# A change to a kernel

A Trainium2 kernel in raw Bass. Each change is traced through the code before it is run; then its result is given, and at the end why.

## The inputs

The reference program's inputs, by name, type and shape:

~~~text
L0_attn_x: float32 [8, 1024, 512]
L0_attn_W1: float32 [512, 3072]
L0_attn_b1: float32 [3072]
L0_attn_W2: float32 [1024, 512]
L0_attn_b2: float32 [512]
L0_attn_init_h: float32 [1024]
L0_ffn_gate_w: float32 [512, 32]
L0_ffn_shared_gate_w: float32 [512, 1024]
L0_ffn_shared_up_w: float32 [512, 1024]
L0_ffn_shared_down_w: float32 [1024, 512]
L0_ffn_routed_gate_w: float32 [32, 512, 1024]
L0_ffn_routed_up_w: float32 [32, 512, 1024]
L0_ffn_routed_down_w: float32 [32, 1024, 512]
~~~

## The kernel

This version passes the check below. Parts that the changes do not touch are left out, as marked.

~~~python
from contextlib import ExitStack
import concourse.bass as bass
from concourse import mybir
ALU = mybir.AluOpType
ACT = mybir.ActivationFunctionType
F32 = mybir.dt.float32
F32R = mybir.dt.float32r
BF16 = mybir.dt.bfloat16
I32 = mybir.dt.int32
U32 = mybir.dt.uint32
AX_X = mybir.AxisListType.X
P = 128
CHUNK = 512
TILES = CHUNK // P
EPS = 1e-5
UNIT = 32
PIECE = 384
SIZES = (8, 10, 12)
class Shapes:
    def __init__(self, x, W1, gate_w, sgw):
# ... lines 21 to 25 left out
        self.E = gate_w.shape[1]
        self.I = sgw.shape[1]
        self.NI = self.I // P
        self.NCH = self.T // CHUNK
# ... lines 30 to 45 left out
    def sem(self, name):
        self.sems.append(self.nc.alloc_semaphore(name))
        return self.sems[-1]
# ... lines 49 to 54 left out
def round_hi(act, hi, raw, done):
    act.activation(hi, raw, ACT.Copy).then_inc(done, 1)
def leave_lo(eng, lo, raw, hi, done):
    eng.tensor_tensor(lo, raw, hi, ALU.subtract).then_inc(done, 1)
def at_least(eng, sem, value):
    if not isinstance(value, int) or value > 0:
        eng.wait_ge(sem, value)
FIRST_PIECE, FIRST_UNIT, FIRST_THIRD, FULL, LAST = range(5)
def shared_sweep(nc, z, x, gate_w, sgw, suw, sdw, xT, xT_dram, xs_dram, ss_dram, onehot, ident, tok_dram,
                 slot, token, plan, b1, b1s, init_h, i0):
    NT, T = z.NT, z.T
    N = NT * z.E
    KD, NI, E, D, I, NCH = z.KD, z.NI, z.E, z.D, z.I, z.NCH
    x_v = x.rearrange("b s d -> (b s) d").rearrange("(c q p) d -> c p q d", q=TILES, p=P)
    xs_v = xs_dram.rearrange("(c q p) d -> c p q d", q=TILES, p=P)
    ss_t = ss_dram.rearrange("(t p) d -> t p d", p=P)
    with ExitStack() as ctx:
        k = Kit(nc, ctx)
        gup = [k.sb(f"gu_{h}", [P, 2, KD, I], F32R) for h in ("hi", "lo")]
        dnp = [k.sb(f"dn_{h}", [P, NI, D], F32R) for h in ("hi", "lo")]
        rt = k.sb("router", [P, KD, 2, E], F32R)
# ... lines 76 to 87 left out
        part("router", [rt[:, :, n, :] for n in range(2)], gate_w.rearrange("(k p) e -> p k e", p=P))
# ... lines 89 to 94 left out
        down_part(TILES - 1)
        x_in = k.sb("x_in", [P, 2, TILES, D])
        xn = k.sb("xn", [P, TILES, D])
        stats = k.sb("stats", [P, TILES, 6])
        mv = k.sb("mv", [P, 2, TILES, 2])
        std = k.sb("std", [P, TILES])
        r0 = k.sb("r0", [P, TILES])
        vr = k.sb("vr", [P, TILES])
        vrr = k.sb("vrr", [P, TILES])
        half = k.sb("half", [P, TILES])
        rstd = k.sb("rstd", [P, 2, TILES])
        rs = k.sb("rs", [P, TILES])
        logits = k.sb("logits", [P, TILES, E])
        top = k.sb("top", [P, TILES, 8])
        topi = k.sb("topi", [P, TILES, 8], U32)
        topf = k.sb("topf", [P, TILES])
        score = k.sb("score", [P, TILES])
        iota_e = k.sb("iota_e", [P, E])
        TB = CHUNK // E
        pieces = [(t, min(t + TB, NT)) for t in range(0, NT, TB)]
        assert len(pieces) <= 4 and N <= TILES * D
        flat = lambda a: a.rearrange("p q d -> p (q d)")[:, 0:N]
        tot = flat(x_in[:, 0]).rearrange("p (e t) -> p e t", e=E)
        incl = flat(x_in[:, 1]).rearrange("p (e t) -> p e t", e=E)
        base = flat(xn[:]).rearrange("p (e t) -> p e t", e=E)
        cand = flat(x_in[:, 0]).rearrange("p (t e) -> p t e", e=E)
        before = k.sb("before", [P, P], BF16)
        ones = k.sb("ones", [P, P], BF16)
        count = k.sb("count", [P, E])
        count_i = k.sb("count_i", [P, E], I32)
        full_i = k.sb("full_i", [P, E], I32)
        last_i = k.sb("last_i", [P, E], I32)
        amount = k.sb("amount", [P, 3, E])
        before_next = k.sb("before_next", [P, 3, E])
        off = k.sb("off", [P, E])
        slot_f = k.sb("slot_f", [P, NT])
# ... lines 131 to 137 stand in the diff
        psY = [k.ps(f"psY{i}", [P, D]) for i in range(2)]
        psT = k.ps("psT", [P, KD, P])
        psL = k.ps("psL", [2 * E, CHUNK])
        by_token = psT[:].rearrange("p k t -> p (k t)")[:, 0:TILES * 2 * E].rearrange("p (q e) -> p q e", q=TILES)
        def turned(c, q):
# ... lines 143 to 154 stand in the diff
        xn_done = k.sem("xn_done")
        xpose_done = k.sem("xpose_done")
        xhi_done = k.sem("xhi_done")
        xlo_done = k.sem("xlo_done")
        logits_mm = k.sem("logits_mm")
        by_expert_done = k.sem("by_expert_done")
        by_token_done = k.sem("by_token_done")
        logits_done = k.sem("logits_done")
        top_done = k.sem("top_done")
        topi_done = k.sem("topi_done")
        topf_done = k.sem("topf_done")
        onehot_done = k.sem("onehot_done")
        score_done = k.sem("score_done")
        xs_done = k.sem("xs_done")
        const_done = k.sem("const_done")
        settled = k.sem("settled1")
        rs_done = k.sem("rs_done")
        sort_const = k.sem("sort_const")
        filled = k.sem("filled")
        small = k.sem("small_loaded")
        piece_mm = k.sem("piece_mm")
        piece_read = k.sem("piece_read")
        sort_step = k.sem("sort_step")
        w_loaded = {key: k.sem(f"w_loaded{n}") for n, key in enumerate(order)}
        w_hi = k.sem("w_hi")
        w_lo = k.sem("w_lo")
        g_mm = k.sem("g_mm")
        u_mm = k.sem("u_mm")
        sg_done = k.sem("sg_done")
        h_done = k.sem("h_done")
        hhi_done = k.sem("hhi_done")
        hlo_done = k.sem("hlo_done")
        y_mm = k.sem("y_mm")
        y_copied = k.sem("y_copied")
        block = ctx.enter_context(nc.Block())
        def chunks(eng, one):
# ... lines 191 to 193 left out
                with eng.Fori(1, NCH // 2 - 1) as it:
                    for j in range(2):
                        one(it * 2 + j, j, it, True, True)
            it = NCH // 2 - 1
            for j in range(2):
                one(it * 2 + j, j, it, j == 0, False)
        def nxt(c, j, it):
            return c + 1, 1 - j, it + j
        def nxt2(c, j, it):
            return c + 2, j, it + 1
        def weights(c, b, split):
            if isinstance(c, int) and c == 0:
                if b % 2 == 0 and b + 2 < NI:
                    split((0, b // 2 + 1))
                    split((1, b // 2 + 1))
                elif b % 2 == 1:
                    split(("down", b // 2))
        @block.sync
        def _(sp):
            def load(c, j, it):
                at_least(sp, xs_stored, (c - 1) * 16)
                sp.dma_start(x_in[:, j], x_v[c]).then_inc(x_loaded[j], 16)
            def store_xT(c, j, it):
                sp.wait_ge(xlo_done, (c + 1) * TILES)
                sp.dma_start(xT_dram[c], xT[j][:].bitcast(F32)).then_inc(xT_stored[j], 16)
            def store_xs(c, j, it):
                sp.wait_ge(xs_done, (c + 1) * TILES)
                sp.dma_start(xs_v[c], x_in[:, j]).then_inc(xs_stored, 16)
            def one(c, j, it, more, more2):
                if more2 and not (isinstance(c, int) and c == 0):
                    load(*nxt2(c, j, it))
                if more:
                    store_xT(*nxt(c, j, it))
                for q in range(TILES):
                    if q == TILES // 2 and more:
# ... lines 229 to 235 stand in the diff
                if n == 1:
                    load(1, 1, 0)
                elif key == (1, TILES - 1):
                    store_xT(0, 0, 0)
                    store_xs(0, 0, 0)
                    if NCH > 2:
                        load(2, 0, 1)
            sp.wait_ge(sort_const, 4)
            for s0, s1 in ((0, P), (P, z.ROWS)):
                sp.dma_start(tok_dram[s0 * P:s1 * P].rearrange("(s p) a -> s (p a)", p=P),
                             fill[0:s1 - s0]).then_inc(filled, 16)
            sp.dma_start(b1s[:], b1.rearrange("(g p) -> p g", p=P),
                         allow_slow_non_contiguous=True).then_inc(small, 16)
            sp.dma_start(i0[:], init_h.rearrange("(g p) -> p g", p=P),
                         allow_slow_non_contiguous=True).then_inc(small, 16)
            chunks(sp, one)
            sp.wait_ge(filled, 32)
            sp.wait_ge(small, 32)
            sp.wait_ge(xs_stored, 16 * NCH)
            for j in range(2):
                sp.wait_ge(xT_stored[j], 16 * (NCH // 2))
                sp.wait_ge(y_stored[j], 16 * (NCH * TILES // 2))
        @block.gpsimd
        def _(pool):
            pool.iota(iota_e[:], [[1, E]], base=0, channel_multiplier=0,
                      allow_small_or_imprecise_dtypes=True).then_inc(const_done, 1)
            pool.memset(eps[:], EPS).then_inc(const_done, 1)
            pool.memset(ident[:], 0.0).then_inc(const_done, 1)
            pool.wait_ge(const_done, 3)
            pool.affine_select(out=ident[:], in_=ident[:], compare_op=ALU.not_equal, fill=1.0, base=0,
                               pattern=[[-1, P]], channel_multiplier=1).then_inc(const_done, 1)
            def prep(c, j, it):
                pool.wait_ge(r0_done, c + 1)
                settle(pool, settled)
                pool.tensor_scalar(vr[:], mv[:, j, :, 1], EPS, None, ALU.add).then_inc(newton, 1)
# ... lines 271 to 281 left out
            def scale(c, j, it):
# ... lines 283 to 289 left out
                for q in range(TILES):
                    pool.tensor_scalar(x_in[:, j, q], x_in[:, j, q], mv[:, j, q, 0:1], rs[:, q:q + 1],
                                       ALU.subtract, ALU.mult).then_inc(xs_done, 1)
            def one(c, j, it, more, more2):
                if more2:
                    prep(*nxt2(c, j, it))
                if more:
                    scale(*nxt(c, j, it))
# ... lines 298 to 302 left out
            pool.wait_ge(sort_const, 4)
            pool.affine_select(out=before[:], in_=before[:], compare_op=ALU.is_gt, fill=0.0, base=0,
                               pattern=[[1, P]], channel_multiplier=-1).then_inc(sort_const, 1)
            prep(1, 1, 0)
            scale(0, 0, 0)
            chunks(pool, one)
        @block.scalar
        def _(act):
            act.wait_ge(const_done, 4)
            def hi(key):
                act.wait_ge(w_loaded[key], 16)
                round_hi(act, parts[key][0][0], parts[key][2], w_hi)
            def roots(c, j, it):
                act.wait_ge(mv_done, (c + 1) * TILES)
                at_least(act, r0_done, c)
                act.activation(std[:], mv[:, j, :, 1], ACT.Sqrt, bias=eps[:, 0:1]).then_inc(std_done, 1)
            def x_hi(c, j, it, q):
                act.wait_ge(xpose_done, c * TILES + q + 1)
                if q == 0:
                    at_least(act, xT_stored[j], it * 16)
                    at_least(act, u_mm, (c - 1) * NI)
                act.activation(xT[j][:, 0, :, q * P:(q + 1) * P], turned(c, q), ACT.Copy).then_inc(xhi_done, 1)
            def scores(c, j, it):
                act.wait_ge(top_done, (c + 1) * TILES)
                at_least(act, rs_done, c)
                act.activation(score[:], top[:, :, 0], ACT.Sigmoid).then_inc(score_done, 1)
            def h_hi(c, b):
                act.wait_ge(h_done, c * NI + b + 1)
                if b == 0:
                    at_least(act, y_mm, c * TILES)
                act.activation(hT[:, 0, b], h[:, b % 2], ACT.Copy).then_inc(hhi_done, 1)
            def one(c, j, it, more, more2):
                for b in range(NI):
                    act.wait_ge(g_mm, c * NI + b + 1)
                    at_least(act, hhi_done, c * NI + b - 1)
                    at_least(act, hlo_done, c * NI + b - 1)
# ... lines 339 to 347 stand in the diff
                for q in range(TILES):
                    act.wait_ge(y_mm, c * TILES + q + 1)
                    at_least(act, y_stored[q % 2], (c * (TILES // 2) + q // 2) * 16)
# ... lines 351 to 364 stand in the diff
            dve.wait_ge(const_done, 4)
            def lo(key):
                dve.wait_ge(w_hi, order.index(key) + 1)
# ... lines 368 to 375 stand in the diff
                dve.wait_ge(stats_done, (c + 1) * TILES)
                at_least(dve, xs_done, (c - 1) * TILES)
                at_least(dve, xn_done, (c - 1) * TILES)
                settle(dve, settled)
                for q in range(TILES):
                    dve.bn_aggr(mv[:, j, q], stats[:, q]).then_inc(mv_done, 1)
            def normalise(c, j, it):
                dve.wait_ge(std_done, c + 1)
                at_least(dve, newton, c * 5)
                dve.reciprocal(r0[:], std[:]).then_inc(r0_done, 1)
                dve.wait_ge(newton, c * 5 + 5)
                at_least(dve, xpose_done, c * TILES)
                for q in range(TILES):
                    dve.tensor_scalar(xn[:, q], x_in[:, j, q], mv[:, j, q, 0:1], rstd[:, j, q:q + 1],
                                      ALU.subtract, ALU.mult).then_inc(xn_done, 1)
            def x_lo(c, j, it, q):
                dve.wait_ge(xhi_done, c * TILES + q + 1)
                sl = slice(q * P, (q + 1) * P)
                dve.tensor_tensor(xT[j][:, 1, :, sl], turned(c, q), xT[j][:, 0, :, sl], ALU.subtract)\
                    .then_inc(xlo_done, 1)
            def experts_out(c, j, it):
# ... lines 397 to 403 stand in the diff
                dve.tensor_reduce(logits[:], by_token.rearrange("p q (h e) -> p q e h", h=2), AX_X, ALU.add)\
                    .then_inc(logits_done, 1)
                dve.wait_ge(logits_done, c + 1)
                at_least(dve, score_done, c)
                settle(dve, settled)
                for q in range(TILES):
                    dve.max(top[:, q], logits[:, q]).then_inc(top_done, 1)
                dve.wait_ge(top_done, (c + 1) * TILES)
                at_least(dve, topf_done, c)
                settle(dve, settled)
                for q in range(TILES):
                    dve.max_index(topi[:, q], top[:, q], logits[:, q]).then_inc(topi_done, 1)
                dve.wait_ge(topi_done, (c + 1) * TILES)
                at_least(dve, onehot_done, c * TILES)
                dve.tensor_copy(topf[:], topi[:, :, 0]).then_inc(topf_done, 1)
                dve.wait_ge(topf_done, c + 1)
                for q in range(TILES):
                    dve.tensor_scalar(onehot[:, bass.ds(c * TILES + q, 1), :].rearrange("p a e -> p (a e)"),
                                      iota_e[:], topf[:, q:q + 1], None, ALU.is_equal).then_inc(onehot_done, 1)
            def h_mul(c, b):
                dve.wait_ge(sg_done, c * NI + b + 1)
                dve.wait_ge(u_mm, c * NI + b + 1)
                dve.tensor_tensor(h[:, b % 2], h[:, b % 2], psU[b % 2][:], ALU.mult).then_inc(h_done, 1)
            def h_lo(c, b):
                dve.wait_ge(hhi_done, c * NI + b + 1)
                dve.tensor_tensor(hT[:, 1, b], h[:, b % 2], hT[:, 0, b], ALU.subtract).then_inc(hlo_done, 1)
            steps = [0]
            def link(ins):
                steps[0] += 1
                ins.then_inc(sort_step, 1)
                dve.wait_ge(sort_step, steps[0])
            def counts(n):
                t0, t1 = pieces[n]
                dve.wait_ge(piece_mm, n + 1)
                dve.tensor_copy(tot[:, :, t0:t1], psY[n % 2][:, 0:(t1 - t0) * E].rearrange("p (t e) -> p e t", e=E))\
                    .then_inc(piece_read, 1)
            def sort(b):
                if b == 0:
                    dve.wait_ge(xs_stored, 16 * NCH)
                elif b in (1, 2):
                    for n in range(2 * b - 2, min(2 * b, len(pieces))):
                        counts(n)
                elif b == 3:
# ... lines 447 to 449 left out
                elif b == 4:
# ... lines 451 to 459 left out
                elif b == 5:
# ... lines 461 to 464 left out
                    link(dve.tensor_copy(plan[:, LAST], last_i[:]))
                    link(dve.tensor_scalar(plan[:, LAST], plan[:, LAST], 1.0, float(SIZES[0]), ALU.add, ALU.max))
                    for size, wanted in zip(SIZES[1:], SIZES):
                        for n in range(wanted + 1, size):
                            link(dve.scalar_tensor_tensor(plan[:, LAST], plan[:, LAST], float(n), plan[:, LAST],
                                                          ALU.is_equal, ALU.add))
                    dve.tensor_scalar(amount[:, 0], plan[:, FULL], 1.0, None, ALU.add)
                    dve.scalar_tensor_tensor(amount[:, 1], plan[:, FULL], float(PIECE // UNIT), plan[:, LAST],
                                             ALU.mult, ALU.add)
                    link(dve.scalar_tensor_tensor(amount[:, 2], plan[:, LAST], float(2 * P // UNIT), plan[:, FULL],
                                                  ALU.is_gt, ALU.add))
                    for n in range(3):
                        ins = dve.tensor_tensor_scan(before_next[:, n], amount[:, n], amount[:, n], 0.0, ALU.add, ALU.max)
                    link(ins)
                    link(dve.tensor_tensor(plan[:, 0:3], before_next[:], amount[:], ALU.subtract))
                    link(dve.scalar_tensor_tensor(off[:], plan[:, FIRST_UNIT], float(UNIT), base[:, :, 0],
                                                  ALU.mult, ALU.subtract))
                elif b == 6:
                    for e in range(E):
                        ins = dve.tensor_scalar(base[:, e, :], base[:, e, :], off[:, e:e + 1], None, ALU.add)
                    link(ins)
                elif b == 7:
                    for n, (t0, t1) in enumerate(pieces):
                        dve.wait_ge(piece_mm, len(pieces) + n + 1)
                        dve.tensor_tensor(cand[:, t0:t1], psY[n % 2][:, 0:(t1 - t0) * E].rearrange("p (t e) -> p t e", e=E),
                                          base[:, :, t0:t1].rearrange("p e t -> p t e"), ALU.add).then_inc(piece_read, 1)
                    dve.wait_ge(piece_read, 2 * len(pieces))
            def slots():
                link(dve.tensor_tensor(cand, cand, onehot[:], ALU.mult))
                link(dve.tensor_reduce(slot_f[:], cand, AX_X, ALU.add))
                link(dve.tensor_copy(slot[:], slot_f[:]))
            def one(c, j, it, more, more2):
                for b in range(NI):
                    if not more:
                        sort(b)
# ... lines 500 to 508 stand in the diff
                if more2:
                    moments(*nxt2(c, j, it))
                if more:
                    experts_out(*nxt(c, j, it))
                if more2:
                    normalise(*nxt2(c, j, it))
                if more:
                    route(*nxt(c, j, it))
                if not more:
                    slots()
            def start(c):
                for q in range(TILES):
                    stats_of(c, c, 0, q)
                moments(c, c, 0)
# ... lines 523 to 536 stand in the diff
            pe.wait_ge(const_done, 4)
            def transposes(c, j, it, q):
                pe.wait_ge(xn_done, c * TILES + q + 1)
                if not (isinstance(c, int) and c == 0):
                    pe.wait_ge(xlo_done, c * TILES + q)
                    if q == 0:
                        pe.wait_ge(logits_done, c)
                for kb in range(KD):
                    mm = pe.transpose(turned(c, q)[:, kb, :], xn[:, q, kb * P:(kb + 1) * P], ident[:])
                mm.then_inc(xpose_done, 1)
            def router(c, j, it):
                pe.wait_ge(xlo_done, (c + 1) * TILES)
                at_least(pe, by_expert_done, c)
                for kb in range(KD):
                    for a in range(2):
                        mm = pe.matmul(psL[:], rt[:, kb].rearrange("p h e -> p (h e)"), xT[j][:, a, kb, :],
                                       start=(kb == 0 and a == 0), stop=(kb == KD - 1 and a == 1))
                mm.then_inc(logits_mm, 1)
            def turn_logits(c, j, it):
# ... lines 556 to 562 stand in the diff
                for w, b0, n0 in ((ones, 0, 0), (before, 5, len(pieces))):
                    here = range(2 * (b - b0), min(2 * (b - b0) + 2, len(pieces))) if b0 <= b < b0 + 2 else ()
                    for n in here:
                        t0, t1 = pieces[n]
                        if n0 + n == 0:
                            pe.wait_ge(sort_const, 5)
                            pe.wait_ge(onehot_done, NT)
                            pe.wait_ge(y_copied, (NCH - 1) * TILES)
                        at_least(pe, piece_read, n0 + n - 1)
                        pe.matmul(psY[n % 2][:, 0:(t1 - t0) * E], w[:], cols[:, t0 * E:t1 * E],
                                  start=True, stop=True).then_inc(piece_mm, 1)
            def one(c, j, it, more, more2):
                first = isinstance(c, int) and c == 0
                for b in range(NI):
                    cols = slice(b * P, (b + 1) * P)
                    for m, bank, done, freed in ((0, psG[b % 2], g_mm, sg_done), (1, psU[b % 2], u_mm, h_done)):
                        if first and b % 2 == 0:
                            pe.wait_ge(w_lo, order.index((m, b // 2)) + 1)
                        at_least(pe, freed, c * NI + b - 1)
                        for kb in range(KD):
# ... lines 583 to 590 stand in the diff
                    router(*nxt(c, j, it))
                if not more:
                    pe.wait_ge(piece_read, 2 * len(pieces))
                for q in range(TILES):
                    sl = slice(q * P, (q + 1) * P)
                    at_least(pe, y_copied, c * TILES + q - 1)
                    for kb in range(NI):
                        if q == 0:
                            pe.wait_ge(hlo_done, c * NI + kb + 1)
                            if first and kb % 2 == 0:
                                pe.wait_ge(w_lo, order.index(("down", kb // 2)) + 1)
                        mm = matmul_pairs(pe, psY[q % 2][:], (hT[:, 0, kb, sl], hT[:, 1, kb, sl]),
                                          (dnp[0][:, kb, :], dnp[1][:, kb, :]), kb == 0, kb == NI - 1)
                    mm.then_inc(y_mm, 1)
                    if more and q == 0:
# ... lines 606 to 614 stand in the diff
    KD, NB, D, B, NCH = z.KD, z.NB, z.D, z.B, z.NCH
    CPS = z.S // CHUNK
    assert CPS == 2 and B >= 2
    UPS = CPS * NB
    ss_t = ss_dram.rearrange("(t p) d -> t p d", p=P)
    GI, GF, GH = 2, 1, 0
    SIGMOID_SET, TINY = "sigmoid_and_others", 1e-30
    with ExitStack() as ctx:
        k = Kit(nc, ctx)
        w1 = [k.sb(f"w1_{h}", [P, KD, 3 * z.DIN], F32R) for h in ("hi", "lo")]
        w2 = [k.sb(f"w2_{h}", [P, NB, D], F32R) for h in ("hi", "lo")]
        w1v = W1.rearrange("(k p) n -> p k n", p=P)
        w2v = W2.rearrange("(k p) n -> p k n", p=P)
        def w1_part(w, kb):
            return w.rearrange("p k (g n) -> p k g n", g=3)[:, :, :, kb * P:(kb + 1) * P]
        bh5 = k.sb("bh5", [P, NB])
        b2all = k.sb("b2all", [P, D])
        one_row = k.sb("one_row", [1, P])
        tiny = k.sb("tiny", [P, 1])
        start = k.sb("start", [P, NB])
        state = k.sb("state", [P, NB])
        i1 = k.sb("init_sigmoid", [P, NB])
        lf = k.sb("log_f", [P, CHUNK])
        li = k.sb("log_i", [P, CHUNK])
        gh = k.sb("g_h", [P, CHUNK])
        df = k.sb("log_ratio", [P, CHUNK])
        pa = k.sb("pa", [P, CHUNK])
        qb = k.sb("qb", [P, CHUNK])
        hs = k.sb("hs", [P, CHUNK])
        hT = k.sb("rhT", [P, 2, CHUNK], F32R)
        y = k.sb("ry", [P, TILES, D])
        b2row = k.sb("b2row", [1, D])
        numbers = k.sb("numbers", [1, z.E + z.MOST + 1])
        last_place = k.sb("last_place", [1, z.E])
        less = k.sb("less", [1, z.E])
        piece_expert = k.sb("piece_expert", [1, z.E + z.MOST + 1])
# ... lines 651 to 657 left out
        gate = [k.ps(f"gate{n}", [P, CHUNK]) for n in range(4)]
# ... lines 659 to 683 left out
        def bias(g, kb):
# ... lines 685 to 693 left out
        def _(sp):
# ... lines 695 to 700 left out
            def load(c, j):
                sp.wait_ge(h_mm, (c - 1) * NB)
                sp.dma_start(xT[j][:].bitcast(F32), xT_dram[c - CPS]).then_inc(xT_loaded[j], 16)
# ... lines 704 to 712 left out
            load(2, 0)
            store(1, (B - 1) * CPS + 1)
            if B > 2:
                with sp.Fori(1, B - 1) as seq:
                    c0 = seq * CPS
                    load(c0 + 1, 1)
                    store(c0, c0 - CPS)
                    load(c0 + 2, 0)
                    store(c0 + 1, c0 + 1 - CPS)
            c0 = (B - 1) * CPS
            load(c0 + 1, 1)
# ... lines 724 to 729 left out
        def _(pool):
# ... lines 731 to 734 left out
            def tail(U, kb):
                pool.wait_ge(scan_done, U + 1)
                settle(pool, settled)
                pool.tensor_copy(state[:, kb:kb + 1], hs[:, CHUNK - 1:CHUNK]).then_inc(state_done, 1)
            def body(u0, seq, first):
                for n in range(UPS):
                    U, kb = u0 + n, n % NB
                    if first:
# ... lines 743 to 749 left out
        def _(act):
# ... lines 751 to 757 left out
            def hi(kb):
                j, n = kb % 2, kb // 2 + 1
                act.wait_ge(w1_loaded[j], n * 16 * KD)
                round_hi(act, w1_part(w1[0][:], kb), raw1[j], w1_hi)
                act.wait_ge(w2_loaded[j], n * 16)
                round_hi(act, w2[0][:, kb, :], raw2[j], w2_hi)
            hi(0)
            hi(1)
            def body(u0, seq, first):
                act.preload_act_table_set(SIGMOID_SET)
                for n in range(UPS):
# ... lines 769 to 771 left out
                    act.activation(lf[:], bank(n, 0)[:], ACT.Sigmoid, bias=bias(GF, kb)).then_inc(sf_done, 1)
                    if not (first and n == 0):
                        split(U - 1)
                    act.wait_ge(i_mm, U + 1)
                    act.activation(li[:], bank(n, 1)[:], ACT.Sigmoid, bias=bias(GI, kb)).then_inc(si_done, 1)
                    act.wait_ge(sf_done, U + 1)
                    act.activation(lf[:], lf[:], ACT.Ln, bias=tiny[:, 0:1]).then_inc(lnf_done, 1)
                    act.wait_ge(si_done, U + 1)
                    act.activation(li[:], li[:], ACT.Ln, bias=tiny[:, 0:1]).then_inc(lni_done, 1)
                    act.wait_ge(h_mm, U + 1)
                    act.wait_ge(bg_done, U)
                    act.activation(gh[:], bank(n, 2)[:], ACT.Sigmoid, bias=bias(GH, kb)).then_inc(sh_done, 1)
# ... lines 784 to 787 left out
                    if first and n + 2 < NB:
                        hi(n + 2)
# ... lines 790 to 792 left out
        def _(dve):
# ... lines 794 to 796 left out
            def scan(U, n):
# ... lines 798 to 806 left out
                first = start if n < NB else state
                dve.tensor_tensor_scan(hs[:], pa[:], qb[:], first[:, kb:kb + 1], ALU.mult, ALU.add)\
# ... lines 809 to 820 left out
            def lo(kb):
                j = kb % 2
                dve.wait_ge(w1_hi, kb + 1)
                leave_lo(dve, w1_part(w1[1][:], kb), raw1[j], w1_part(w1[0][:], kb), w1_lo)
                dve.wait_ge(w2_hi, kb + 1)
                leave_lo(dve, w2[1][:, kb, :], raw2[j], w2[0][:, kb, :], w2_lo)
            lo(0)
# ... lines 828 to 830 left out
            lo(1)
# ... lines 832 to 854 left out
            def body(u0, seq, first):
                for n in range(UPS):
                    U, kb = u0 + n, n % NB
                    lag = not (first and n == 0)
# ... lines 859 to 862 left out
                    dve.scalar_tensor_tensor(lf[:], bank(n, 0)[:], bias(GF, kb), lf[:], ALU.add, ALU.min)\
                        .then_inc(logf_done, 1)
                    dve.wait_ge(lni_done, U + 1)
                    dve.scalar_tensor_tensor(li[:], bank(n, 1)[:], bias(GI, kb), li[:], ALU.add, ALU.min)\
# ... lines 867 to 875 left out
                    if first and n + 2 < NB:
                        lo(n + 2)
                    if kb == 0 and lag:
                        output(seq * CPS + n // NB - 1)
                    if first and n >= NB:
# ... lines 881 to 890 left out
        def _(pe):
# ... lines 892 to 895 left out
            def outputs(U, n, c):
                kb = n % NB
                pe.wait_ge(hi_done, U + 1)
                if isinstance(U, int) and U < NB:
# ... lines 900 to 902 left out
                for q in range(TILES):
                    for w in w2:
                        pe.matmul(psY[q][:], hT[:, 0, q * P:(q + 1) * P], w[:, kb, :],
                                  start=kb == 0 and w is w2[0], stop=False)
                pe.wait_ge(lo_done, U + 1)
                for q in range(TILES):
                    mm = pe.matmul(psY[q][:], hT[:, 1, q * P:(q + 1) * P], w2[0][:, kb, :],
                                   start=False, stop=kb == NB - 1)
                    if kb == NB - 1 and q < TILES - 1:
                        mm.then_inc(y_mm, 1)
                mm.then_inc(out_mm, 1)
            def gate_mm(n, g, third, j, done):
                kb = n % NB
                cols = slice(third * z.DIN + kb * P, third * z.DIN + (kb + 1) * P)
                for kk in range(KD):
                    mm = matmul_pairs(pe, bank(n, g)[:], (w1[0][:, kk, cols], w1[1][:, kk, cols]),
                                      (xT[j][:, 0, kk, :], xT[j][:, 1, kk, :]), kk == 0, kk == KD - 1)
                mm.then_inc(done, 1)
            def body(u0, seq, first):
                for n in range(UPS):
# ... lines 923 to 925 left out
                    if first and n < NB:
                        pe.wait_ge(w1_lo, n + 1)
                    if not (first and n < 2):
# ... lines 929 to 934 left out
                    if not (first and n == 0):
# ... lines 936 to 938 left out
def routed_sweep(nc, z, x, rgw, ruw, rdw, xs_dram, ss_dram, tok_dram, orders, listed, ident, out):
    KD, NI, D, E, T, NU = z.KD, z.NI, z.D, z.E, z.T, z.NU
    GROUPS = PIECE // P
    STEP = P // UNIT
    SR = NU // STEP
# ... lines 944 to 954 left out
    with ExitStack() as ctx:
# ... lines 956 to 1016 left out
        def third(eng, n, there, absent):
            if isinstance(n, int):
# ... lines 1019 to 1081 left out
        def _(pool):
# ... lines 1083 to 1085 left out
            def index(at, g, rows=P):
                return at[0:rows, g * STEP:g * STEP + 1]
# ... lines 1088 to 1090 left out
            for g in range(GROUPS):
                fetch(xg[g][:], xs_dram, index(at_x, g), xg_loaded[g])
            for g in range(GROUPS):
                fetch(yo[g][:], x_rows, index(at_x, g), out_stored[g])
            for g in range(GROUPS):
                pool.wait_ge(out_stored[g], 16)
            def gathers(p, u, nxt):
# ... lines 1098 to 1100 left out
                pool.tensor_copy(at_x[:], gather_at[:, bass.ds(nxt, WIDE)]).then_inc(at_x_done, 1)
# ... lines 1102 to 1104 left out
                for g in range(GROUPS):
                    fetch(xg[g][:], xs_dram, index(at_x, g), xg_loaded[g])
# ... lines 1107 to 1109 left out
                for g in range(GROUPS):
                    fetch(ss[g][:], ss_dram, index(at_s, g), ss_loaded[g])
                    fetch(xr[g][:], x_rows, index(at_s, g), xr_loaded[g])
# ... lines 1113 to 1119 left out
            def scatter(p, g, rows):
                pool.wait_ge(yo_done[g], p + 1)
                settle(pool, settled)
                pool.indirect_dma_start(
                    out=out_rows, out_offset=bass.IndirectOffsetOnAxis(ap=index(at_out, g, rows), axis=0),
                    in_=yo[g][0:rows], in_offset=None, bounds_check=T - 1, oob_is_err=False).then_inc(out_stored[g], 16)
            def scatters(p, n):
                for g in range(2):
                    scatter(p, g, P)
                if isinstance(n, int):
# ... lines 1130 to 1175 left out
        def _(act):
            act.sem_inc(sg_done, 2)
            def x_hi(p, g):
                act.wait_ge(turned_x, p * GROUPS + g + 1)
                act.activation(xT[:, 0, :, turned(g)], psX[:], ACT.Copy).then_inc(xhi, 1)
            split_hi(act, 0, 0)
            for g in range(GROUPS):
                x_hi(0, g)
            for q in range(1, PARTS):
                split_hi(act, q, 0)
            def piece(p, e, n, split):
# ... lines 1187 to 1198 left out
                def hi(q):
                    if split:
                        if q < D0:
                            act.wait_ge(u_mm, p * NI + 2 * q + 2)
                        elif q == D0:
                            act.wait_ge(d0_mm, p * 2 + 4)
                        else:
                            for g in range(GROUPS):
                                act.wait_ge(y_mm[g], p + 2)
                        split_hi(act, q, e + 1)
                for b in range(NI):
                    silu(b)
                    if b == NI - 2:
                        hi(2)
                    if b == NI - 1:
                        act.wait_ge(u_mm, p * NI + NI)
                        x_hi(p + 1, 0)
                    h_hi(b)
                    if b == 2 or b == 4:
                        hi(b // 2 - 1)
                hi(NQ - 1)
                for g in range(1, GROUPS):
                    x_hi(p + 1, g)
                hi(D0)
# ... lines 1223 to 1228 left out
                hi(D1)
            experts(act, piece)
        @block.vector
        def _(dve):
# ... lines 1233 to 1235 left out
            def x_lo(p, g):
                dve.wait_ge(xhi, p * GROUPS + g + 1)
                dve.tensor_tensor(xT[:, 1, :, turned(g)], psX[:], xT[:, 0, :, turned(g)], ALU.subtract).then_inc(xlo, 1)
# ... lines 1239 to 1252 left out
            for g in range(GROUPS):
                x_lo(0, g)
            for q in range(1, PARTS):
                split_lo(dve, q, 0)
            def piece(p, e, n, split):
# ... lines 1258 to 1264 left out
                def lo(q):
                    if split:
                        split_lo(dve, q, e + 1)
# ... lines 1268 to 1278 left out
                for b in range(NI):
                    h_mul(b)
                    if b == NI - 1:
                        x_lo(p + 1, 0)
                    h_lo(b)
                    if b == 2 or b == 4:
                        lo(b // 2 - 1)
                lo(2)
                x_lo(p + 1, 1)
                lo(NQ - 1)
                x_lo(p + 1, 2)
                lo(D0)
# ... lines 1291 to 1302 left out
                lo(D1)
            experts(dve, piece)
        @block.tensor
        def _(pe):
# ... lines 1307 to 1309 left out
            def turn_x(p, g):
                pe.wait_ge(xg_loaded[g], (p + 1) * 16)
                at_least(pe, xlo, p * GROUPS + g)
                for kb in range(KD):
                    mm = pe.transpose(psX[:, kb, :], xg[g][:, kb * P:(kb + 1) * P], ident[:])
                mm.then_inc(turned_x, 1)
# ... lines 1316 to 1319 left out
            for n in range(STEP):
                mm = pe.transpose(psY[0][:, n * SR:(n + 1) * SR], back[:, n * P:(n + 1) * P], ident[0:SR, 0:SR])
            mm.then_inc(turned_table, 1)
# ... lines 1323 to 1326 left out
            def up_part(p, e, n):
                N = n * UNIT
                def up(b, m, bank, done):
                    q, cols = b // 2, slice(b % 2 * P, b % 2 * P + P)
                    for kb in range(KD):
                        mm = matmul_pairs(pe, bank[b % 2][:, 0:N],
                                          [pair(w[q][:])[:, m, kb, cols] for w in (whi, wlo)],
                                          [xT[:, a, kb, 0:N] for a in range(2)], kb == 0, kb == KD - 1)
                    mm.then_inc(done, 1)
# ... lines 1336 to 1344 left out
            def down(half, g):
                q = D0 + half
                for kb in range(KH):
                    b = half * KH + kb
                    for a, w in ((0, whi), (0, wlo), (1, whi)):
                        mm = pe.matmul(psY[g][:], hT[:, a, b, g * P:(g + 1) * P], w[q][:, kb, :],
                                       start=b == 0 and a == 0 and w is whi, stop=b == NI - 1 and a == 1)
                return mm
# ... lines 1353 to 1375 left out
def moe_recurrent_kernel(nc, x, W1, b1, W2, b2, init_h, gate_w, sgw, suw, sdw, rgw, ruw, rdw, out):
    z = Shapes(x, W1, gate_w, sgw)
    xT_dram = nc.dram_tensor("xT_dram", [z.NCH, P, 2, z.KD, CHUNK], F32).ap()
# ... lines 1379 to 1381 left out
    with ExitStack() as ctx:
        k = Kit(nc, ctx)
        ident = k.sb("ident", [P, P])
# ... lines 1385 to 1392 left out
        xT = [transposed.enter_context(nc.sbuf_tensor(f"xT{j}", [P, 2, z.KD, CHUNK], F32R)) for j in range(2)]
        with nc.sbuf_tensor("onehot", [P, z.NT, z.E], BF16) as onehot:
            shared_sweep(nc, z, x, gate_w, sgw, suw, sdw, xT, xT_dram, xs_dram, ss_dram, onehot, ident,
# ... lines 1396 to 1399 left out
        routed_sweep(nc, z, x, rgw, ruw, rdw, xs_dram, ss_dram, tok_dram, orders, listed, ident, out)
# ... lines 1401 to 1417 left out
~~~

## The check

Each version is built for the chip and then run in the instruction-level simulator with its race detector on. The run must end, and the outputs must be finite and agree with the reference within bounds. A version can fail by a data race, a semaphore race, a deadlock, NaN or inf, wrong values, a read of memory that it has not written, or a refusal by the build. The simulator fills memory that was never written with NaN and refuses most reads of bytes that still belong to an earlier tile.

## Change 1, to the kernel above

~~~diff
--- before.py
+++ after.py
@@ -131,7 +131,6 @@
         fill = k.sb("fill", [P, P], I32)
         eps = k.sb("eps", [P, 1])
         h = k.sb("h_act", [P, 2, CHUNK])
-        by_expert = h[0:2 * E, 0]
         hT = k.sb("hT", [P, 2, NI, CHUNK], F32R)
         psG = [k.ps(f"psG{i}", [P, CHUNK]) for i in range(2)]
         psU = [k.ps(f"psU{i}", [P, CHUNK]) for i in range(2)]
@@ -143,12 +142,21 @@
             if isinstance(c, int) and c == 0 and q > 0:
                 return (psG[0], psG[1], psU[0])[q - 1][:].rearrange("p (k t) -> p k t", k=KD)
             return psT[:]
+        def by_expert(c):
+            if isinstance(c, int) and c == 0:
+                return onehot[0:2 * E].rearrange("p t e -> p (t e)")[:, N - 2 * CHUNK:N].bitcast(F32)
+            return h[0:2 * E, 0]
+        def turned_after(c, b):
+            after = (2, 3, 5, 6) if isinstance(c, int) and c == 0 else (0, 2, 4, 6)
+            return after.index(b) if b in after else None
+        x0_loaded = [k.sem(f"x0_loaded{q}") for q in range(TILES - 1)]
         x_loaded = [k.sem(f"x_loaded{j}") for j in range(2)]
         xs_stored = k.sem("xs_stored")
         xT_stored = [k.sem(f"xT_stored{j}") for j in range(2)]
         y_stored = [k.sem(f"y_stored{j}") for j in range(2)]
         stats_done = k.sem("stats_done")
         mv_done = k.sem("mv_done")
+        std_first = k.sem("std_first")
         std_done = k.sem("std_done")
         r0_done = k.sem("r0_done")
         newton = k.sem("newton")
@@ -229,7 +237,8 @@
                         store_xs(*nxt(c, j, it))
                     sp.wait_ge(y_copied, c * TILES + q + 1)
                     sp.dma_start(ss_t[c * TILES + q][:, 0:D], y[:, q % 2]).then_inc(y_stored[q % 2], 16)
-            load(0, 0, 0)
+            for q in range(TILES):
+                sp.dma_start(x_in[:, 0, q], x_v[0][:, q]).then_inc((x0_loaded + x_loaded[0:1])[q], 16)
             for n, key in enumerate(order):
                 at_least(sp, w_lo, n - 1)
                 sp.dma_start(parts[key][2], parts[key][1]).then_inc(w_loaded[key], 16)
@@ -339,9 +348,11 @@
                     act.activation(h[:, b % 2], psG[b % 2][:], ACT.Silu).then_inc(sg_done, 1)
                     if b >= 1:
                         h_hi(c, b - 1)
-                    if more and b % 2 == 0:
-                        x_hi(*nxt(c, j, it), b // 2)
+                    if more and turned_after(c, b) is not None:
+                        x_hi(*nxt(c, j, it), turned_after(c, b))
                     weights(c, b, hi)
+                    if b == 3 and isinstance(c, int) and c == 0:
+                        scores(c, j, it)
                 h_hi(c, NI - 1)
                 if more2:
                     roots(*nxt2(c, j, it))
@@ -351,14 +362,15 @@
                     act.activation(y[:, q % 2], psY[q % 2][:], ACT.Copy).then_inc(y_copied, 1)
                     if more and q == 0:
                         scores(*nxt(c, j, it))
+            act.activation(std[:, 0:1], eps[:], ACT.Sqrt, bias=eps[:, 0:1]).then_inc(std_first, 1)
+            act.wait_ge(std_first, 1)
             roots(0, 0, 0)
             hi("router")
+            hi((0, 0))
             for q in range(TILES):
                 x_hi(0, 0, 0, q)
-            hi((0, 0))
             hi((1, 0))
             roots(1, 1, 0)
-            scores(0, 0, 0)
             chunks(act, one)
         @block.vector
         def _(dve):
@@ -368,8 +380,11 @@
                 (hi_part, lo_part), _, raw_part = parts[key]
                 leave_lo(dve, lo_part, raw_part, hi_part, w_lo)
             def stats_of(c, j, it, q):
+                if isinstance(c, int) and c == 0:
+                    dve.wait_ge((x0_loaded + x_loaded[0:1])[q], 16)
+                elif q == 0:
+                    dve.wait_ge(x_loaded[j], (it + 1) * 16)
                 if q == 0:
-                    dve.wait_ge(x_loaded[j], (it + 1) * 16)
                     at_least(dve, mv_done, c * TILES)
                 dve.bn_stats(stats[:, q], x_in[:, j, q]).then_inc(stats_done, 1)
             def moments(c, j, it):
@@ -397,7 +412,7 @@
                 dve.wait_ge(logits_mm, c + 1)
                 at_least(dve, hhi_done, c * NI - 1)
                 at_least(dve, hlo_done, c * NI - 1)
-                dve.tensor_copy(by_expert, psL[:]).then_inc(by_expert_done, 1)
+                dve.tensor_copy(by_expert(c), psL[:]).then_inc(by_expert_done, 1)
             def route(c, j, it):
                 dve.wait_ge(by_token_done, c + 1)
                 at_least(dve, topi_done, c * TILES)
@@ -500,9 +515,16 @@
                     h_mul(c, b)
                     if b >= 1:
                         h_lo(c, b - 1)
-                    if more and b % 2 == 0:
-                        x_lo(*nxt(c, j, it), b // 2)
+                    if more and turned_after(c, b) is not None:
+                        x_lo(*nxt(c, j, it), turned_after(c, b))
                     weights(c, b, lo)
+                    if isinstance(c, int) and c == 0:
+                        if b == 0:
+                            experts_out(c, j, it)
+                        elif b == 1:
+                            normalise(*nxt(c, j, it))
+                        elif b == 2:
+                            route(c, j, it)
                     if more2 and b >= NI - TILES:
                         stats_of(*nxt2(c, j, it), b - NI + TILES)
                 h_lo(c, NI - 1)
@@ -523,14 +545,11 @@
             start(0)
             normalise(0, 0, 0)
             lo("router")
+            lo((0, 0))
             for q in range(TILES):
                 x_lo(0, 0, 0, q)
-            experts_out(0, 0, 0)
-            lo((0, 0))
             lo((1, 0))
             start(1)
-            route(0, 0, 0)
-            normalise(1, 1, 0)
             chunks(dve, one)
         @block.tensor
         def _(pe):
@@ -556,7 +575,7 @@
                 pe.wait_ge(by_expert_done, c + 1)
                 settle(pe, settled)
                 for q in range(TILES):
-                    mm = pe.transpose(by_token[:, q, :], by_expert[:, q * P:(q + 1) * P], ident[0:2 * E, 0:2 * E])
+                    mm = pe.transpose(by_token[:, q, :], by_expert(c)[:, q * P:(q + 1) * P], ident[0:2 * E, 0:2 * E])
                 mm.then_inc(by_token_done, 1)
             def sort(b):
                 cols = onehot[:].rearrange("p t e -> p (t e)")
@@ -583,8 +602,12 @@
                             mm = matmul_pairs(pe, bank[:], (gup[0][:, m, kb, cols], gup[1][:, m, kb, cols]),
                                               (xT[j][:, 0, kb, :], xT[j][:, 1, kb, :]), kb == 0, kb == KD - 1)
                         mm.then_inc(done, 1)
-                    if more and b % 2 == 0:
-                        transposes(*nxt(c, j, it), b // 2)
+                    if first and b == 0:
+                        router(c, j, it)
+                    if first and b == 1:
+                        turn_logits(c, j, it)
+                    if more and turned_after(c, b) is not None:
+                        transposes(*nxt(c, j, it), turned_after(c, b))
                     if not more:
                         sort(b)
                 if more:
@@ -606,9 +629,7 @@
                         turn_logits(*nxt(c, j, it))
             for q in range(TILES):
                 transposes(0, 0, 0, q)
-            pe.wait_ge(w_lo, 1)
-            router(0, 0, 0)
-            turn_logits(0, 0, 0)
+            pe.wait_ge(xlo_done, TILES)
             chunks(pe, one)
 def recurrence_sweep(nc, z, xT, xT_dram, W1, b1s, W2, b2, i0, ss_dram, slot, token, tok_dram, plan,
                      orders, listed):
~~~

### Trace

1. Hunks, in order.
   - `by_expert` stops being a view of `h` and becomes `by_expert(c)`: for chunk 0 it is a bitcast tail of `onehot`, otherwise `h[0:2 * E, 0]`.
   - New: `turned_after`, `x0_loaded` (3 semaphores), `std_first`.
   - SP: the load of chunk 0 is split into four DMAs.
   - ACT: `x_hi` of the next chunk is placed by `turned_after`, and `scores(0)` moves to b == 3. A first Sqrt is added, and `hi((0, 0))` goes before the `x_hi` loop.
   - DVE: waits in `stats_of` change. `experts_out(0)`, `normalise(1)` and `route(0)` move into chunk 0 at b = 0, 1 and 2. `lo((0, 0))` moves up.
   - PE: `router(0)` moves to b = 0 and `turn_logits(0)` to b = 1. Transposes are placed by `turned_after`, and the prologue waits for `xlo_done`.

2. Does the split load share a semaphore unsafely? The semaphores are `(x0_loaded + x_loaded[0:1])[q]`, so q = 0, 1, 2 take their own and q = 3 takes `x_loaded[0]`. Each receives 16, and `stats_of` waits for 16 on the matching one. The chunk 2 load adds 16 to `x_loaded[0]`, and its reader waits for (1 + 1)*16 = 32. That load is issued behind `w_lo` and `xs_stored` waits, long after the first 16. One semaphore per in-flight DMA is what the Trainium skill's page on DMA asks for; closed.

3. The early Sqrt reads `eps[:]` and writes `std[:, 0:1]`. ACT has waited for `const_done` 4, which covers the memset of `eps`. `roots(0)` then overwrites `std`, after `act.wait_ge(std_first, 1)`. Both orders are present.

4. Size and bytes of `by_expert(0)`: `[:, N - 2 * CHUNK:N]` is 1024 bf16 elements, bitcast to 512 fp32, matching `psL` `[2 * E, CHUNK]`. DVE writes all of it in `experts_out`. PE reads it in `turn_logits` after `by_expert_done` 1. Chunk 0's one-hot writes come in `route(0)`, behind `by_token_done` 1. No unwritten read arises here.

5. Prologue order of weights. ACT runs router, x_hi 0..3 and (1,0), with (0,0) before x_hi; DVE does router, (0,0), x_lo 0..3, (1,0). Relative weight order stays router, (0,0), (1,0), so counts 1, 2, 3 of `w_hi` and `w_lo` keep their meaning. The definition of `order` is left out, but the relative order of the calls did not change.
   The removed `pe.wait_ge(w_lo, 1)` protected `router(0)`. That call now follows the b = 0 up matmuls, which wait for `order.index((1, 0)) + 1`, a later count than the router's. Covered.

6. PSUM banks in the prologue. Chunk 0 transposes use `psT`, `psG[0]`, `psG[1]`, `psU[0]`. The first matmuls write `psG[0]` after `pe.wait_ge(xlo_done, TILES)`. Each `x_lo` follows the matching `xhi_done`, so both readers of each bank have finished. `psT` is next written by `turn_logits(0)`, also behind that wait.

7. PE in chunk 0, c = 0:
   - b = 0: gate, up, then `router(0)`: `logits_mm` = 1. `turned_after(0, 0)` is None.
   - b = 1: gate, up, then `turn_logits(0)` waits `by_expert_done` 1, transposes into `by_token` (inside `psT`), `by_token_done` = 1. `turned_after(0, 1)` is None.
   - b = 2: gate, up, then `turned_after(0, 2)` = `(2, 3, 5, 6).index(2)` = 0, so `transposes(1, 1, 0, 0)` is issued. Its waits are `xn_done` 5, `xlo_done` 4, and with q == 0 `pe.wait_ge(logits_done, c)`, that is, `logits_done` >= 1.

8. DVE in chunk 0:
   - b = 0: `h_mul(0, 0)`, weight splits, `experts_out(0)`: `by_expert_done` = 1.
   - b = 1: `h_mul(0, 1)`, `h_lo(0, 0)`, the down split, then `normalise(1)`. It waits `std_done` 2 and `newton` 10; `roots(1)` is in ACT's prologue and Pool's `prep(1)` needs `r0_done` 2, which `normalise(1)` itself gives before it waits for 10. `xn_done` reaches 8.
   - b = 2: `h_mul(0, 2)`, `h_lo(0, 1)`, then `if more and turned_after(c, b) is not None: x_lo(...)` calls `x_lo(1, 1, 0, 0)`, whose wait is `xhi_done` >= 1*4 + 0 + 1 = 5. Only after that come `weights` and `elif b == 2: route(c, j, it)`.

9. Question: who supplies `logits_done` 1? Its increment is on `dve.tensor_reduce(logits[:], ...)`, printed inside `route`. The prologue call `route(0, 0, 0)` is deleted. The only remaining source of the first count is the call at b == 2 on DVE, placed behind the `x_lo` of step 8.

10. Who supplies `xhi_done` 5? ACT at b = 2 runs `x_hi(1, 1, 0, 0)`, with `act.wait_ge(xpose_done, c * TILES + q + 1)` = 5. The prologue transposes gave 4. Count 5 comes from the PE transposes of step 7, blocked on `logits_done` 1.
   The ring is: PE waits for DVE's `route(0)`; `route(0)` stands behind DVE's `x_lo` waiting for `xhi_done` 5; that waits for ACT; ACT waits for `xpose_done` 5 from PE. Each engine's stream waits in program order, so nothing later can jump ahead.

11. Could the ring be avoided by c not being int 0? The opening of `chunks` is left out, but `isinstance(c, int) and c == 0` already selects the first-chunk weight splits, and without an integer first trip `route(0)` would never run at all. With `more` true in chunk 0 the ring holds for every timing.

12. Remaining places. `scores(0)` at ACT b == 3 waits `top_done` 4, also from `route(0)`; it sits behind the same block. For c >= 1 the set is `(0, 2, 4, 6)`, the former placement. `h_hi` and `h_lo` before the block keep their counts: `h_lo(0, 1)` needs `hhi_done` 2, given by ACT's `h_hi(0, 1)` at b = 2 before `x_hi`.

13. Weighing: nothing printed up to b = 2 of chunk 0 gives an unordered access; the onehot tail, bank reuse and split load all close. The three-engine wait ring is met on every schedule, on the first chunk. The forecast is a hang.

Verdict before the run: it deadlocks (chance of passing: 3 in 100).

### Result

The version deadlocked.

~~~text
DeadlockException: Deadlock detected!
simulate(): machine quiescent with 47 timeline(s) still parked — deadlock:
  core 0 I-1151: parked on SemWait { wait: SyncWait { sync_type: semaphore, id: 118, ant_name: Some("xhi_done"), wait_mode: sem_ge_imm, wait_value: Some(5), wait_reg: None }, receive_overhead_ns: 7 }
  core 0 I-2058: parked on SemWait { wait: SyncWait { sync_type: semaphore, id: 123, ant_name: Some("logits_done"), wait_mode: sem_ge_imm, wait_value: Some(1), wait_reg: None }, receive_overhead_ns: 29 }
[cut]
~~~

## Trying a fix

Steps 7 to 10 found it: the parked waits are `xhi_done` 5 in DVE's `x_lo` and `logits_done` 1 in PE's `transposes`. `route(0)` must precede that `x_lo`; directly after `normalise(1)` at b == 1 it does, behind work PE issues unaided.

~~~diff
--- before.py
+++ after.py
@@ -524,5 +524,4 @@
                         elif b == 1:
                             normalise(*nxt(c, j, it))
-                        elif b == 2:
                             route(c, j, it)
                     if more2 and b >= NI - TILES:
~~~

At b == 1 `route(0)` needs only `by_token_done` 1, which PE gives in its own b == 1 after `by_expert_done` 1 from DVE's b == 0. `logits_done` 1 then releases the transposes before DVE reaches `x_lo`. `scores(0)` at ACT b == 3 still follows `top_done` 4. The remaining risk is a second fault hidden behind the hang, in the left-out Pool waits or the borrowed `onehot` bytes; the printed counts close. Chance of passing: 87 in 100.

The patched version passed the check.

The run confirms that the ring is gone and no second fault was met; the patched version was not run on a chip. The patch cures the fault. It gives up the slot at `b == 2`: DVE's `h_mul(0, 2)` now follows `route(0)`. By the printed waits, a place directly before the `x_lo` call at `b == 2` would also break the ring.

"behind work PE issues unaided" is false: `turn_logits(0)` has `pe.wait_ge(by_expert_done, c + 1)`, which DVE raises. "needs only `by_token_done` 1" holds for other engines' counts; `route` also waits for DVE's own `logits_done`, `top_done`, `topi_done` and `topf_done`.

## Why change 1 failed

The rule comes from the code: each engine's stream meets its waits in program order, so an increment queued behind a wait that depends on it never comes. Before the change, `route(0, 0, 0)` stood in DVE's prologue, ahead of `chunks(dve, one)` and so of every `x_lo` of chunk 1. A chip would be harmed too (not run): the Trainium skill's page on debugging hangs names unsatisfiable semaphore waits as a cause of hangs.

The trace in hindsight. The forecast was right. Steps 7 to 10 hold and decided it.

Step 5 rested on the left-out definition of `order`, step 11 on the left-out opening of `chunks`. The result supports step 11: the integer first trip occurs. The patched version still has the split load, the `onehot` view, the early Sqrt and the dropped `pe.wait_ge(w_lo, 1)`, which supports the closings of steps 2 to 6 in the simulator; no run tested these hunks one by one.

To carry over. When a call is moved, for instance from a prologue into a loop body, check on each engine that the call which raises a semaphore to a given count is issued before any wait on that same engine that depends, directly or through other engines, on that count.
